# A change to a kernel

A Trainium2 kernel in raw Bass. Each change is traced through the code before it is run; then its result is given, and at the end why.

## The inputs

From the reference program:

~~~python
kernel_name = 'mk_decoder_preln_d1_seqx_r8_05e152'
~~~

The reference program's inputs, by name, type and shape:

~~~text
x: float32 [32, 128, 128]
ctx_1024: float32 [32, 128, 128]
L0_attn_w_qkv: float32 [384, 128]
L0_attn_w_out: float32 [128, 128]
L0_xattn_Wq: float32 [128, 128]
L0_xattn_bq: float32 [128]
L0_xattn_Wk: float32 [128, 128]
L0_xattn_bk: float32 [128]
L0_xattn_Wv: float32 [128, 128]
L0_xattn_bv: float32 [128]
L0_xattn_Wo: float32 [128, 128]
L0_xattn_bo: float32 [128]
L0_ffn_gate_w: float32 [128, 8]
L0_ffn_w1: float32 [8, 128, 512]
L0_ffn_w2: float32 [8, 512, 128]
~~~

## The kernel

This version passes the check below. Parts that the changes do not touch are left out, as marked.

~~~python
import math
import numpy as np
import concourse.bass as bass
from concourse import mybir
P = 128
B = 32
HEADS, HD = 16, 8
BLK = 32
NBLK = P // BLK
G = 4
NG = HEADS // G
WIN = 2 * BLK
PAIRS = HEADS // 2
VC = 2 * HD + 2
SELF_WINDOW, CROSS_WINDOW = 32, 16
# ... lines 16 to 18 left out
E, F, TOPK = 8, 512, 2
FC = F // P
TOKENS = B * P
CAP = TOKENS + P
ROW = P + 4
SLOTS = (TOKENS * TOPK + E * (P - 1)) // P
U = 8
BLOCKS = -(-SLOTS // U) * U
C_IDENT = 0
# ... lines 28 to 31 left out
C_GROUP = C_HEAD + G
C_BEFORE = C_GROUP + NG
C_IOTA = C_BEFORE + P
C_ROWNO = C_IOTA + E
C_REGION = C_ROWNO + 1
C_BLOCKNO = C_REGION + E
C_END = C_BLOCKNO + BLOCKS
KEYS_OF = [(0, None), (0, 1), (2, 1), (2, 3)]
BLOCK_ORDER = (0, 2, 1, 3)
def shape_constants():
# ... lines 42 to 52 left out
    for q in range(P):
        for slot in range(2):
            block = KEYS_OF[q // BLK][slot]
            for k in range(BLK):
                if block is None:
                    own, cross = False, k < min(q + 1, CROSS_WINDOW - 1 - q)
                else:
                    key = block * BLK + k
                    own = key <= q and q - key < SELF_WINDOW
# ... lines 62 to 73 left out
def build(nc, x_in, ctxT_in, consts_in, wself_in, wcross_in, cols_in, rows_in, gate_in, w1_in, w2_in, out, parts=3):
    from contextlib import ExitStack
    F32, BF16, I32, U32 = mybir.dt.float32, mybir.dt.bfloat16, mybir.dt.int32, mybir.dt.uint32
    ALU, ACT, AX = mybir.AluOpType, mybir.ActivationFunctionType, mybir.AxisListType
    ctx = ExitStack()
    with ctx:
        def sb(name, shape, dt=F32):
            return ctx.enter_context(nc.sbuf_tensor(name, shape, dt))
        def pb(name):
            return ctx.enter_context(nc.psum_tensor(name, [P, 512], F32))
        def sem(name):
            return ctx.enter_context(nc.semaphore(name))
        sent = nc.dram_tensor("sent_rows", [(E + 1) * CAP, ROW], F32, kind="Internal").ap()
        results = nc.dram_tensor("expert_results", [TOPK * TOKENS, P], F32, kind="Internal").ap()
        x = sb("x", [P, B * P])
        consts = sb("consts", [P, C_END])
        wself = sb("wself", [P, 6 * P])
        wcross = sb("wcross", [P, 4 * P])
        cols = sb("cols", [P, 2])
        rows = sb("rows", [P, 2 * P])
        gate = sb("gate", [P, E])
        w1 = sb("w1", [P, E * F])
        w2 = sb("w2", [P, E * F])
        ident_bf = sb("ident_bf", [P, P], BF16)
# ... lines 98 to 110 stand in the diff
        turned_sin = sb("turned_sin", [P, 2, P])
        qk = sb("qk", [P, 2, P])
        q_groups = sb("q_groups", [P, NG, P])
# ... lines 114 to 117 left out
        values = sb("values", [P, 2, NBLK, PAIRS, VC])
        inv_sum = sb("inv_sum", [P, PAIRS, 2])
        att = sb("att", [P, P])
        attT = sb("attT", [P, P])
        p_scores = [pb("p_scores0"), pb("p_scores1")]
        p_probsT = [pb("p_probsT0"), pb("p_probsT1")]
# ... lines 124 to 143 stand in the diff
        count_i = sb("count_i", [P, E], I32)
        nblocks_i = sb("nblocks_i", [P, E], I32)
        nblocks = sb("nblocks", [P, E])
        ends = sb("ends", [P, 4, E])
        skip = sb("skip", [P, E])
# ... lines 149 to 155 stand in the diff
        hiddenT = sb("hiddenT", [P, FC, P])
        weighted = sb("weighted", [P, U, P])
        result_at = sb("result_at", [P, U], U32)
        p_gotT, p_hidden, p_hiddenT, p_y = p_misc[:, 0:P], p_scores[0], p_probsT[0], p_att[:, 0:P]
        CH = 4
        back = sb("back", [P, 2, TOPK, CH, P])
        s_x = [sem(f"x_loaded{i}") for i in range(2)]
        s_w = sem("weights_loaded")
        s_moe_w = sem("expert_weights_loaded")
        s_const = sem("constants_made")
        s_zero = sem("buffers_cleared")
        s_ctx = [sem(f"ctx_loaded{i}") for i in range(2)]
        s_stats, s_mv, s_ve, s_rstd = sem("stats_made"), sem("mean_var_made"), sem("var_eps_made"), sem("rstd_made")
        s_xn, s_xTraw, s_xT = sem("xn_made"), sem("xT_in_psum"), sem("xT_made")
        s_bo = sem("bo_added")
        s_qkraw, s_rot, s_qk = sem("qk_in_psum"), sem("rotary_parts"), sem("qk_made")
        s_spread = sem("qk_spread")
        s_scores, s_max, s_shifted = sem("scores_made"), sem("max_made"), sem("scores_shifted")
        s_probs, s_pTraw, s_pT = sem("probs_made"), sem("probsT_in_psum"), sem("probsT_made")
# ... lines 175 to 182 stand in the diff
        s_back = [sem(f"results_sent{i}") for i in range(U)]
        s_gTraw, s_gT, s_up, s_gelu = sem("gotT_in_psum"), sem("gotT_made"), sem("hidden_in_psum"), sem("hidden_made")
        s_hTraw, s_hT, s_down, s_y = sem("hiddenT_in_psum"), sem("hiddenT_made"), sem("y_in_psum"), sem("y_weighted")
        s_read = [sem(f"results_read{i}") for i in range(2)]
        s_plain = sem("waits_standing_alone")
        s_sum, s_out = sem("results_added"), sem("out_written")
        block = ctx.enter_context(nc.Block())
        def cv(at, n):
            return consts[:, at:at + n]
        def x_of(n):
            return x[:, bass.ts(n, P)]
        ident = cv(C_IDENT, P)
        def key_step(j):
            first, second = KEYS_OF[j]
            at = BLOCK_ORDER.index(first)
            return at, (NBLK if second is None else BLOCK_ORDER.index(second)) - at
        def pair_of_blocks(tile, j):
            at, step = key_step(j)
            n = tile.ndim if hasattr(tile, "ndim") else 2
            if n == 2:
                v = tile.rearrange("p (b k) -> p b k", k=BLK)
# ... lines 204 to 218 stand in the diff
            if not isinstance(value, int) or value > 0:
                eng.wait_ge(s, value)
        def plain(eng):
            eng.sem_inc(s_plain, 1)
        @block.sync
        def _(sp):
            xv = x_in.rearrange("b s d -> s b d")
            xs = x[:, :].rearrange("p (b d) -> p b d", d=P)
            sp.dma_start(consts[:, :], consts_in).then_inc(s_w, 16)
# ... lines 228 to 244 left out
            if parts > 2:
# ... lines 246 to 255 left out
                for t in range(B // CH):
                    if t + 1 < B // CH:
                        read(t + 1)
                    sp.wait_ge(s_sum, TOPK * (t + 1))
                    sp.dma_start(ov[:, t * CH:(t + 1) * CH, :], xs[:, t * CH:(t + 1) * CH, :]).then_inc(s_out, 16)
                sp.wait_ge(s_out, 16 * (B // CH))
            if parts < 3:
                sp.wait_ge(s_res, B * parts)
                sp.dma_start(out.rearrange("b s d -> s b d"), x[:, :].rearrange("p (b d) -> p b d", d=P)).then_inc(s_w, 16)
                sp.wait_ge(s_w, 16 * 7)
        def attention(kind):
            base = B * kind
            own = kind == 0
            w = wself if own else wcross
# ... lines 270 to 276 stand in the diff
                    return 2 * h + (c + lead + base)
                if runs(h, c, 1):
                    n = count(1)
                    wait(nc.tensor, s_probs, n)
# ... lines 281 to 284 left out
                    nc.tensor.wait_ge(s_spread, n + 1)
                    for r in range(NG):
                        for j in range(NBLK):
                            out_ = p_scores[r // 2][j * BLK:(j + 1) * BLK, (r % 2) * G * WIN:(r % 2 + 1) * G * WIN]
                            mm = nc.tensor.matmul(out_, q_groups[:, r, j * BLK:(j + 1) * BLK],
                                                  pair_of_blocks(k_heads[:, :, :], j),
                                                  start=False, stop=(r % 2 == 1), skip_group_check=True)
                    mm.then_inc(s_scores, 1)
                if runs(h, c, -1):
                    n = count(-1)
                    nc.tensor.wait_ge(s_att, n + 1)
                    wait(nc.tensor, s_aT, n)
                    wait(nc.tensor, s_res, n)
                    if runs(h, c, 2):
                        nc.tensor.wait_ge(s_xT, count(2) + 1)
                    nc.tensor.transpose(p_attT, att[:, :], ident).then_inc(s_aTraw, 1)
                if runs(h, c, 2):
# ... lines 302 to 307 stand in the diff
                        nc.tensor.matmul(p_qk[:, P:2 * P], wk, xnT[:, (c + 2) % 2, :], start=True, stop=True)
                        nc.tensor.matmul(p_qk[:, 2 * P:3 * P], wqr, q_tokens, start=True, stop=True)
                        nc.tensor.matmul(p_qk[:, 3 * P:4 * P], wkr, xnT[:, (c + 2) % 2, :], start=True, stop=True).then_inc(s_qkraw, 1)
                    else:
                        slot = (c + 2) % 2
                        nc.tensor.matmul(p_qk[:, 0:P], wq, q_tokens, start=True, stop=True)
                        nc.tensor.wait_ge(s_ctx[slot], 16 * h + 16 * ((c + 2) // 2 + 1))
                        nc.tensor.matmul(p_qk[:, P:2 * P], wk, ctxT[:, slot, :], start=True, stop=True).then_inc(s_qkraw, 1)
                if runs(h, c, -1):
# ... lines 317 to 322 stand in the diff
                    wait(nc.tensor, s_pT, n)
                    for m in range(PAIRS):
                        mm = nc.tensor.transpose(p_probsT[m // 4][:, (m % 4) * P:(m % 4 + 1) * P],
                                                 probs[:, m * P:(m + 1) * P], ident)
                    mm.then_inc(s_pTraw, 1)
                if runs(h, c, 1):
                    n = count(1)
                    nc.tensor.wait_ge(s_max, n + 1)
                    for half in range(2):
                        mm = nc.tensor.matmul(p_scores[half][:, :], minus_ident_bf[:, :],
                                              shift[:, half * 8:half * 8 + 8].unsqueeze(2).to_broadcast([P, 8, WIN]),
                                              start=False, stop=True, skip_group_check=True)
                    mm.then_inc(s_shifted, 1)
                if runs(h, c, 3):
                    n = count(3)
# ... lines 338 to 344 stand in the diff
                    src = xnT[:, (c + 2) % 2, :] if own else ctxT[:, (c + 2) % 2, :]
                    for t, j in enumerate((1, 2, 3)):
                        at0, step = key_step(j)
                        for quarter in range(4):
                            pos = at0 + step * (quarter % 2)
                            mm = nc.tensor.matmul(p_v[quarter * BLK:(quarter + 1) * BLK, t * P:(t + 1) * P],
                                                  src[:, pos * BLK:(pos + 1) * BLK], wv, start=True, stop=True)
                    mm.then_inc(s_vraw, 1)
                if runs(h, c, 0):
                    n = count(0)
                    slot = c % 2
# ... lines 356 to 368 stand in the diff
                    n = count(-1)
# ... lines 370 to 375 stand in the diff
                    wait(nc.scalar, s_attraw, n)
                    for half in range(2):
                        a = nc.scalar.copy(probsT[:, 4 * half:4 * half + 4, :],
                                           p_probsT[half][:, :].rearrange("p (m q) -> p m q", q=P))
                    a.then_inc(s_pT, 1)
                if runs(h, c, 1):
                    n = count(1)
                    nc.scalar.wait_ge(s_shifted, n + 1)
                    wait(nc.scalar, s_pTraw, n)
                    for half in range(2):
                        a = nc.scalar.activation(probs[:, half * 512:half * 512 + 512], p_scores[half][:, :], ACT.Exp, scale=SCALE)
                    a.then_inc(s_probs, 1)
                if runs(h, c, 3):
                    n = count(3)
                    nc.scalar.wait_ge(s_xTraw, n + 1)
# ... lines 391 to 399 stand in the diff
                    wait(nc.gpsimd, s_scores, n)
                    nc.gpsimd.tensor_tensor(k_heads[:, :, 0:P], qk[:, 1:2, :].to_broadcast([P, G, P]),
# ... lines 402 to 417 stand in the diff
                    wait(nc.vector, s_shifted, n)
                    for half in range(2):
                        a = nc.vector.tensor_reduce(shift[:, half * 8:half * 8 + 8],
                                                    p_scores[half][:, :].rearrange("p (h k) -> p h k", k=WIN), AX.X, ALU.max)
                    a.then_inc(s_max, 1)
                if runs(h, c, -1):
                    n = count(-1)
                    nc.vector.wait_ge(s_proj, n + 1)
# ... lines 426 to 446 stand in the diff
                    pairs = p_att[:, 0:PAIRS * VC].rearrange("p (m v) -> p m v", v=VC)
                    nc.vector.reciprocal(inv_sum[:, :, :], pairs[:, :, 2 * HD:VC]).then_inc(s_inv, 1)
                    nc.vector.wait_ge(s_inv, n + 1)
                    wait(nc.vector, s_aTraw, n)
                    nc.vector.tensor_tensor(att[:, :].rearrange("p (m t d) -> p m t d", t=2, d=HD),
                                            pairs[:, :, 0:2 * HD].rearrange("p m (t d) -> p m t d", t=2),
                                            inv_sum[:, :, :].unsqueeze(3).to_broadcast([P, PAIRS, 2, HD]), ALU.mult).then_inc(s_att, 1)
                if runs(h, c, 2):
                    n = count(2)
                    slot = (c + 2) % 2
# ... lines 457 to 460 left out
                    for t in range(2):
                        lo = t * WIN
                        for j0, j1, n_rows in ((1, NBLK, WIN), (0, 1, BLK)):
                            src_j = 0 if j0 == 0 else j0 - 1
                            src = p_v[lo:lo + n_rows, src_j * P:(src_j + j1 - j0) * P].rearrange(
                                "p (j m t d) -> p j m t d", m=PAIRS, t=2, d=HD)[:, :, :, t, :]
                            dst = values[lo:lo + n_rows, slot, j0:j1, :, t * HD:(t + 1) * HD]
                            if own:
# ... lines 469 to 602 stand in the diff
            def chain(op):
# ... lines 604 to 611 stand in the diff
            chain(V.tensor_tensor(nblocks[:, :], taken, cv(C_REGION, E), ALU.subtract))
            chain(V.tensor_scalar(count_i[:, :], nblocks[:, :], float(P - 1), None, ALU.add))
            chain(V.tensor_scalar(nblocks_i[:, :], count_i[:, :], 7, None, ALU.arith_shift_right))
            chain(V.tensor_copy(ends[:, 0, :], nblocks_i[:, :]))
            for s_, step in enumerate((1, 2, 4)):
# ... lines 617 to 630 left out
        def expert_steps(eng, step):
            loop_from = U + 1
            turns = (BLOCKS - LEAD - loop_from) // U
            cols = {}
            for c in range(-2, loop_from):
                step(0, c, cols)
            with eng.Fori(0, turns) as h:
                cols = {}
                for c in range(loop_from, loop_from + U):
                    step(h, c, cols)
            cols = {}
# ... lines 642 to 647 left out
        def expert_pe(h, c, cols):
# ... lines 649 to 653 left out
            if block_there(h, c, 0):
                at = col(0)
# ... lines 656 to 660 left out
            if block_there(h, c, -1):
                at = col(-1)
# ... lines 663 to 671 left out
            if block_there(h, c, 0):
                nc.tensor.wait_ge(s_gelu, n + 1)
                wait(nc.tensor, s_hT, n)
                for f in range(FC):
                    mm = nc.tensor.transpose(p_hiddenT[:, f * P:(f + 1) * P], hidden[:, f * P:(f + 1) * P], ident)
                mm.then_inc(s_hTraw, 1)
        def read_rows(h, c, lead, n):
            slot = (c + lead) % U
# ... lines 680 to 698 left out
        def expert_dve(h, c, _):
            n = U * h + c
            if block_there(h, c, -1):
                slot = (c - 1) % U
# ... lines 703 to 712 left out
        def expert_pool(h, c, _):
            n = U * h + c
            if block_there(h, c, -1):
                slot = (c - 1) % U
                nc.gpsimd.wait_ge(s_y, n)
                plain(nc.gpsimd)
                nc.gpsimd.indirect_dma_start(out=results, out_offset=bass.IndirectOffsetOnAxis(ap=result_at[:, slot:slot + 1], axis=0),
                                             in_=weighted[:, slot, :], in_offset=None,
                                             bounds_check=TOPK * TOKENS - 1, oob_is_err=False).then_inc(s_back[slot], 16)
        kinds = [attention(0), attention(1)]
        @block.tensor
        def _(pe):
            pe.wait_ge(s_w, 16 * 6)
# ... lines 726 to 745 stand in the diff
                act.wait_ge(s_padsent, 16 * (E + 1))
                expert_steps(act, expert_act)
        @block.gpsimd
        def _(pool):
            nc.gpsimd.memset(k_heads[:, :, :], 0.0).then_inc(s_zero, 1)
            pool.wait_ge(s_w, 16 * 6)
# ... lines 752 to 760 stand in the diff
                                                 in_=pad_row[:, :], in_offset=None).then_inc(s_padsent, 16)
                expert_steps(pool, expert_pool)
        @block.vector
        def _(dve):
            dve.wait_ge(s_w, 16 * 6)
            nc.vector.tensor_copy(ident_bf[:, :], ident).then_inc(s_const, 1)
            nc.vector.tensor_scalar(minus_ident_bf[:, :], ident, -1.0, None, ALU.mult).then_inc(s_const, 1)
            nc.vector.tensor_copy(masks_bf[:, :], cv(C_MASKS, 2 * WIN)).then_inc(s_const, 1)
            nc.vector.memset(eps[:, :], EPS).then_inc(s_const, 1)
            nc.vector.memset(minus_half[:, :], -0.5).then_inc(s_const, 1)
            nc.vector.memset(ones[:, :], 1.0).then_inc(s_const, 1)
            nc.vector.memset(values[:, :, :, :, :], 0.0).then_inc(s_zero, 1)
            dve.wait_ge(s_zero, 2)
# ... lines 774 to 794 stand in the diff
                    dve.wait_ge(s_read[t % 2], 32 * (t // 2 + 1))
                    for k in range(TOPK):
                        part = x[:, t * CH * P:(t + 1) * CH * P].rearrange("p (b d) -> p b d", d=P)
                        if k:
                            dve.wait_ge(s_sum, TOPK * t + k)
                        nc.vector.tensor_tensor(part, part, back[:, t % 2, k, :, :], ALU.add).then_inc(s_sum, 1)
# ... lines 801 to 829 left out
~~~

## The check

Each version is built for the chip and then run in the instruction-level simulator with its race detector on. The run must end, and the outputs must be finite and agree with the reference within bounds. A version can fail by a data race, a semaphore race, a deadlock, NaN or inf, wrong values, a read of memory that it has not written, or a refusal by the build. The simulator fills memory that was never written with NaN and refuses most reads of bytes that still belong to an earlier tile.

## Change 1, to the kernel above

~~~diff
--- before.py
+++ after.py
@@ -98,13 +98,13 @@
         minus_ident_bf = sb("minus_ident_bf", [P, P], BF16)
         masks_bf = sb("masks_bf", [P, 2 * WIN], BF16)
         ones = sb("ones", [P, P])
-        stats = sb("stats", [P, 6])
-        mean_var = sb("mean_var", [P, 2])
+        stats = sb("stats", [P, 2, 6])
+        mean_var = sb("mean_var", [P, 2, 2])
         eps = sb("eps", [P, 1])
         minus_half = sb("minus_half", [P, 1])
-        var_eps = sb("var_eps", [P, 1])
-        rstd = sb("rstd", [P, 1])
-        xn = sb("xn", [P, P])
+        var_eps = sb("var_eps", [P, 2])
+        rstd = sb("rstd", [P, 2])
+        xn = sb("xn", [P, 2, P])
         xnT = sb("xnT", [P, 2, P])
         ctxT = sb("ctxT", [P, 2, P])
         turned_cos = sb("turned_cos", [P, 2, P])
@@ -124,20 +124,21 @@
         p_qk, p_v, p_att, p_misc = pb("p_qk"), pb("p_v"), pb("p_att"), pb("p_misc")
         p_xT, p_attT, p_proj = p_misc[:, 0:P], p_misc[:, P:2 * P], p_misc[:, 2 * P:3 * P]
         row = sb("row", [P, 2, TOPK, ROW])
-        xT_gate = sb("xT_gate", [P, P])
-        logits = sb("logits", [P, E])
-        top = sb("top", [P, 8])
-        top_at = sb("top_at", [P, 8], U32)
-        top_atf = sb("top_atf", [P, TOPK])
-        ratio = sb("ratio", [P, 1])
-        ratio1 = sb("ratio1", [P, 1])
-        onehot = sb("onehot", [P, TOPK, E])
-        begin = sb("begin", [P, 3, E])
-        place = sb("place", [P, TOPK, E])
-        mine = sb("mine", [P, TOPK, E])
-        slot_f = sb("slot_f", [P, TOPK])
+        xn3 = sb("xn3", [P, 2, P])
+        x3T = sb("x3T", [P, P])
+        logits = sb("logits", [P, 2, E])
+        top = sb("top", [P, 2, 8])
+        top_at = sb("top_at", [P, 2, 8], U32)
+        top_atf = sb("top_atf", [P, 2, TOPK])
+        ratio = sb("ratio", [P, 2, 1])
+        ratio1 = sb("ratio1", [P, 2, 1])
+        onehot = sb("onehot", [P, 2 * TOPK, E])
+        begin = sb("begin", [P, E])
+        place = sb("place", [P, 2 * TOPK, E])
+        mine = sb("mine", [P, 2 * TOPK, E])
+        slot_f = sb("slot_f", [P, 2 * TOPK])
         slot_u = sb("slot_u", [P, 2, TOPK], U32)
-        result_no = sb("result_no", [P, 2])
+        result_no = sb("result_no", [P, 2, TOPK])
         pad_row = sb("pad_row", [P, ROW])
         pad_f = sb("pad_f", [P, E + 1])
         pad_u = sb("pad_u", [P, E + 1], U32)
@@ -149,7 +150,8 @@
         past = sb("past", [P, BLOCKS, E])
         block_f = sb("block_f", [P, 2, BLOCKS])
         block_tab = sb("block_tab", [P, 2, BLOCKS], I32)
-        p_logits, p_place, p_total = p_v[:, 0:E], p_att[:, 0:16], p_att[:, 16:32]
+        p_x3T = p_qk[:, 3 * P:4 * P]
+        p_logits, p_place, p_total = p_att[:, 160:160 + 2 * E], p_att[:, 192:192 + 2 * TOPK * E], p_att[:, 256:256 + E]
         got = sb("got", [P, U, ROW])
         gotT = sb("gotT", [P, P])
         hidden = sb("hidden", [P, F])
@@ -175,8 +177,10 @@
         s_vraw, s_v = sem("v_in_psum"), sem("v_made")
         s_attraw, s_inv, s_att = sem("att_in_psum"), sem("sums_inverted"), sem("att_made")
         s_aTraw, s_aT, s_proj, s_res = sem("attT_in_psum"), sem("attT_made"), sem("proj_in_psum"), sem("x_updated")
-        s_twin, s_gate, s_route, s_ratio = sem("row_twin_made"), sem("gate_in_psum"), sem("route_steps"), sem("ratio_made")
-        s_onehot, s_placed, s_slot = sem("onehot_made"), sem("places_in_psum"), sem("slots_made")
+        s_ln, s_st3, s_xn3, s_x3Traw, s_x3T = sem("norm_steps"), sem("stats3_made"), sem("xn3_made"), sem("x3T_in_psum"), sem("x3T_made")
+        s_rows, s_gate, s_ratio = sem("rows_filled"), sem("gate_in_psum"), sem("ratio_made")
+        s_choose, s_onehot, s_placed = sem("choosing_steps"), sem("onehot_made"), sem("places_in_psum")
+        s_place, s_slot, s_begun = sem("placing_steps"), sem("slots_made"), sem("begin_moved")
         s_sent = [sem(f"rows_sent{i}") for i in range(2)]
         s_pads, s_padsent, s_table, s_tab = sem("pads_made"), sem("pads_sent"), sem("table_steps"), sem("table_made")
         s_got = [sem(f"rows_got{i}") for i in range(U)]
@@ -204,15 +208,18 @@
                 return v[:, at:at + step + 1:step, :]
             v = tile.rearrange("p h (b k) -> p h b k", k=BLK)
             return v[:, :, at:at + step + 1:step, :]
-        FIRST, LOOP_FROM, LOOP_PAIRS = -4, 2, (B - 6) // 2
-        def steps(eng, step):
-            for c in range(FIRST, LOOP_FROM):
-                step(0, c, 0 <= c + 3 < B)
-            with eng.Fori(0, LOOP_PAIRS) as h:
-                step(h, LOOP_FROM, True)
-                step(h, LOOP_FROM + 1, True)
-            for c in range(LOOP_FROM + 2 * LOOP_PAIRS, B + 1):
-                step(0, c, False)
+        FIRST = -4
+        SPAN = [(2, B), (8, B + 4)]
+        def steps(eng, kind, step):
+            loop_from, last = SPAN[kind]
+            pairs = (B - 4 - loop_from) // 2
+            for c in range(FIRST, loop_from):
+                step(0, c)
+            with eng.Fori(0, pairs) as h:
+                step(h, loop_from)
+                step(h, loop_from + 1)
+            for c in range(loop_from + 2 * pairs, last + 1):
+                step(0, c)
         def runs(h, c, lead):
             return not isinstance(h, int) or 0 <= c + lead < B
         def wait(eng, s, value):
@@ -270,7 +277,7 @@
             wq, wqr, wk, wkr, wv, wo = (
                 [w[:, i * P:(i + 1) * P] for i in range(6)] if own
                 else [w[:, 0:P], None, w[:, P:2 * P], None, w[:, 2 * P:3 * P], w[:, 3 * P:4 * P]])
-            def pe_step(h, c, _):
+            def pe_step(h, c):
                 def at(lead):
                     return 2 * h + (c + lead)
                 def count(lead):
@@ -302,6 +309,8 @@
                     n = count(2)
                     nc.tensor.wait_ge(s_xT, n + 1)
                     wait(nc.tensor, s_qk, n)
+                    if not own and runs(h, c, -3):
+                        nc.tensor.wait_ge(s_x3T, at(-3) + 1)
                     q_tokens = xnT[:, (c + 2) % 2, :].rearrange("p (lo hi k) -> p hi lo k", lo=2, k=BLK)
                     if own:
                         nc.tensor.matmul(p_qk[:, 0:P], wq, q_tokens, start=True, stop=True)
@@ -317,6 +326,8 @@
                     n = count(-1)
                     nc.tensor.wait_ge(s_aT, n + 1)
                     nc.tensor.matmul(p_proj, attT[:, :], wo, start=True, stop=True).then_inc(s_proj, 1)
+                if not own:
+                    route_pe(h, c)
                 if runs(h, c, 0):
                     n = count(0)
                     nc.tensor.wait_ge(s_probs, n + 1)
@@ -338,7 +349,14 @@
                     nc.tensor.wait_ge(s_xn, n + 1)
                     wait(nc.tensor, s_xT, n)
                     wait(nc.tensor, s_res, count(0) if runs(h, c, -1) else 0)
-                    nc.tensor.transpose(p_xT, xn[:, :], ident).then_inc(s_xTraw, 1)
+                    nc.tensor.transpose(p_xT, xn[:, (c + 3) % 2, :], ident).then_inc(s_xTraw, 1)
+                if not own and runs(h, c, -2):
+                    n = at(-2)
+                    nc.tensor.wait_ge(s_xn3, n + 1)
+                    wait(nc.tensor, s_x3T, n)
+                    if runs(h, c, 2):
+                        nc.tensor.wait_ge(s_qk, count(2) + 1)
+                    nc.tensor.transpose(p_x3T, xn3[:, c % 2, :], ident).then_inc(s_x3Traw, 1)
                 if runs(h, c, 2):
                     n = count(2)
                     wait(nc.tensor, s_v, n)
@@ -356,13 +374,15 @@
                     nc.tensor.wait_ge(s_pT, n + 1)
                     nc.tensor.wait_ge(s_v, n + 1)
                     wait(nc.tensor, s_att, n)
+                    if not own:
+                        route_bank(nc.tensor, h, c)
                     for m in range(PAIRS):
                         for j in range(NBLK):
                             mm = nc.tensor.matmul(p_att[j * BLK:(j + 1) * BLK, m * VC:(m + 1) * VC],
                                                   probsT[:, m, j * BLK:(j + 1) * BLK], values[:, slot, j, m, :],
                                                   start=True, stop=True)
                     mm.then_inc(s_attraw, 1)
-            def act_step(h, c, _):
+            def act_step(h, c):
                 def count(lead):
                     return 2 * h + (c + lead + base)
                 if runs(h, c, -1):
@@ -370,6 +390,12 @@
                     nc.scalar.wait_ge(s_aTraw, n + 1)
                     wait(nc.scalar, s_proj, n)
                     nc.scalar.copy(attT[:, :], p_attT).then_inc(s_aT, 1)
+                if not own and runs(h, c, 2):
+                    n = count(2)
+                    nc.scalar.wait_ge(s_qkraw, n + 1)
+                    wait(nc.scalar, s_spread, n)
+                    nc.scalar.activation(qk[:, 1, :], p_qk[:, P:2 * P], ACT.Identity, bias=cols[:, 1:2])
+                    nc.scalar.activation(qk[:, 0, :], p_qk[:, 0:P], ACT.Identity, bias=cols[:, 0:1]).then_inc(s_qk, 1)
                 if runs(h, c, 0):
                     n = count(0)
                     nc.scalar.wait_ge(s_pTraw, n + 1)
@@ -391,9 +417,22 @@
                     wait(nc.scalar, s_vraw, n - 1)
                     nc.scalar.copy(xnT[:, (c + 3) % 2, :].rearrange("p (lo hi k) -> p lo hi k", lo=2, k=BLK),
                                    p_xT.rearrange("p (hi lo k) -> p lo hi k", lo=2, k=BLK)).then_inc(s_xT, 1)
-            def pool_step(h, c, _):
+                if not own:
+                    fill_rows(h, c)
+                    route_act(h, c)
+                    ratio_act(h, c)
+            def pool_step(h, c):
                 def count(lead):
                     return 2 * h + (c + lead + base)
+                if runs(h, c, 4) or (not own and runs(h, c, -2)):
+                    n = count(4)
+                    both = 1 if own else 2
+                    nc.gpsimd.wait_ge(s_mv, n + 1)
+                    wait(nc.gpsimd, s_ln, n)
+                    nc.gpsimd.tensor_tensor(var_eps[:, 0:both], mean_var[:, 0:both, 1:2].squeeze(2) if both == 1 else mean_var[:, :, 1],
+                                            eps[:, 0:1].to_broadcast([P, both]), ALU.add).then_inc(s_ve, 1)
+                    nc.gpsimd.wait_ge(s_ve, n + 1)
+                    nc.gpsimd.tensor_tensor(rstd[:, 0:both], var_eps[:, 0:both], minus_half[:, 0:1].to_broadcast([P, both]), ALU.pow).then_inc(s_rstd, 1)
                 if runs(h, c, 2):
                     n = count(2)
                     nc.gpsimd.wait_ge(s_qk, n + 1)
@@ -402,16 +441,34 @@
                                             cv(C_HEAD, G).unsqueeze(2).to_broadcast([P, G, P]), ALU.mult)
                     nc.gpsimd.tensor_tensor(q_groups[:, :, :], qk[:, 0:1, :].to_broadcast([P, NG, P]),
                                             cv(C_GROUP, NG).unsqueeze(2).to_broadcast([P, NG, P]), ALU.mult).then_inc(s_spread, 1)
-                if runs(h, c, 4):
-                    pool_rstd(count(4))
-                    if not own:
-                        nc.gpsimd.wait_ge(s_xn, count(4) + 1)
-                        nc.gpsimd.tensor_tensor(x_of(2 * h + (c + 4)), x_of(2 * h + (c + 4)), rows[:, P:2 * P], ALU.add).then_inc(s_bo, 1)
-            def dve_step(h, c, _):
+                if not own and runs(h, c, 4):
+                    nc.gpsimd.wait_ge(s_ln, count(4) + 1)
+                    nc.gpsimd.tensor_tensor(x_of(2 * h + (c + 4)), x_of(2 * h + (c + 4)), rows[:, P:2 * P], ALU.add).then_inc(s_bo, 1)
+                if not own:
+                    route_pool(h, c)
+            def dve_step(h, c):
                 def at(lead):
                     return 2 * h + (c + lead)
                 def count(lead):
                     return 2 * h + (c + lead + base)
+                norm_now, norm3_now = runs(h, c, 4), not own and runs(h, c, -2)
+                if norm_now or norm3_now:
+                    n = count(4)
+                    wait(nc.vector, s_rstd, n)
+                    if norm_now:
+                        nc.vector.bn_stats(stats[:, 0, :], x_of(at(4))).then_inc(s_stats, 1)
+                    if norm3_now:
+                        nc.vector.wait_ge(s_res, count(-2) + 1)
+                        nc.vector.bn_stats(stats[:, 1, :], x_of(at(-2))).then_inc(s_st3, 1)
+                    if norm_now:
+                        nc.vector.wait_ge(s_stats, n + 1)
+                        plain(nc.vector)
+                        a = nc.vector.bn_aggr(mean_var[:, 0, :], stats[:, 0, :])
+                    if norm3_now:
+                        nc.vector.wait_ge(s_st3, at(-2) + 1)
+                        plain(nc.vector)
+                        a = nc.vector.bn_aggr(mean_var[:, 1, :], stats[:, 1, :])
+                    a.then_inc(s_mv, 1)
                 if runs(h, c, 1):
                     n = count(1)
                     nc.vector.wait_ge(s_scores, n + 1)
@@ -426,21 +483,29 @@
                     if not own:
                         nc.vector.wait_ge(s_bo, n - base + 1)
                     nc.vector.tensor_tensor(x_of(at(-1)), x_of(at(-1)), p_proj, ALU.add).then_inc(s_res, 1)
-                if runs(h, c, 2):
+                if own and runs(h, c, 2):
                     n = count(2)
                     nc.vector.wait_ge(s_qkraw, n + 1)
                     wait(nc.vector, s_spread, n)
-                    if own:
+                    if True:
                         pq = p_qk[:, :].rearrange("p (t f k) -> p t f k", t=2, f=2)
                         nc.vector.tensor_tensor(turned_cos[:, :, :], pq[:, 0], cv(C_COS, 2 * P).rearrange("p (f k) -> p f k", f=2), ALU.mult)
                         nc.vector.tensor_tensor(turned_sin[:, :, :], pq[:, 1], cv(C_SIN, 2 * P).rearrange("p (f k) -> p f k", f=2), ALU.mult).then_inc(s_rot, 1)
                         nc.vector.wait_ge(s_rot, n + 1)
                         nc.vector.tensor_tensor(qk[:, :, :], turned_cos[:, :, :], turned_sin[:, :, :], ALU.add).then_inc(s_qk, 1)
-                    else:
-                        nc.vector.tensor_scalar(qk[:, 0, :], p_qk[:, 0:P], cols[:, 0:1], None, ALU.add)
-                        nc.vector.tensor_scalar(qk[:, 1, :], p_qk[:, P:2 * P], cols[:, 1:2], None, ALU.add).then_inc(s_qk, 1)
-                if runs(h, c, 4):
-                    dve_stats(at(4), count(4))
+                if norm_now or norm3_now:
+                    n = count(4)
+                    nc.vector.wait_ge(s_rstd, n + 1)
+                    nc.vector.wait_ge(s_mv, n + 1)
+                    if norm3_now:
+                        wait(nc.vector, s_rows, at(-2) - 1)
+                        a = nc.vector.tensor_scalar(xn3[:, c % 2, :], x_of(at(-2)), mean_var[:, 1, 0:1], rstd[:, 1:2],
+                                                    ALU.subtract, ALU.mult).then_inc(s_xn3, 1)
+                    if norm_now:
+                        wait(nc.vector, s_xTraw, n - 1)
+                        a = nc.vector.tensor_scalar(xn[:, c % 2, :], x_of(at(4)), mean_var[:, 0, 0:1], rstd[:, 0:1],
+                                                    ALU.subtract, ALU.mult).then_inc(s_xn, 1)
+                    nc.vector.sem_inc(s_ln, 1)
                 if runs(h, c, 0):
                     n = count(0)
                     nc.vector.wait_ge(s_attraw, n + 1)
@@ -469,134 +534,136 @@
                                 a = nc.vector.tensor_copy(dst, src)
                             else:
                                 bv = rows[lo:lo + n_rows, 0:P].rearrange("p (m t d) -> p m t d", t=2, d=HD)[:, :, t, :]
-                                for j in range(j1 - j0):
-                                    a = nc.vector.tensor_tensor(dst[:, j], src[:, j], bv, ALU.add)
+                                a = nc.vector.tensor_tensor(dst, src, bv.unsqueeze(1).to_broadcast([n_rows, j1 - j0, PAIRS, HD]), ALU.add)
                     a.then_inc(s_v, 1)
-                if runs(h, c, 4):
-                    n = count(4)
-                    dve_normalise(at(4), n, xn[:, :])
+                if not own:
+                    route_dve(h, c)
             return pe_step, act_step, pool_step, dve_step
         def n_is_first(n):
             return isinstance(n, int) and n == 0
-        def pool_rstd(n):
-            nc.gpsimd.wait_ge(s_mv, n + 1)
-            wait(nc.gpsimd, s_xn, n)
-            nc.gpsimd.tensor_tensor(var_eps[:, :], mean_var[:, 1:2], eps[:, :], ALU.add).then_inc(s_ve, 1)
-            nc.gpsimd.wait_ge(s_ve, n + 1)
-            nc.gpsimd.tensor_tensor(rstd[:, :], var_eps[:, :], minus_half[:, :], ALU.pow).then_inc(s_rstd, 1)
-        def dve_stats(at, n):
-            nc.vector.bn_stats(stats[:, :], x_of(at)).then_inc(s_stats, 1)
-            nc.vector.wait_ge(s_stats, n + 1)
-            plain(nc.vector)
-            nc.vector.bn_aggr(mean_var[:, :], stats[:, :]).then_inc(s_mv, 1)
-        def dve_normalise(at, n, dst):
-            nc.vector.wait_ge(s_rstd, n + 1)
-            nc.vector.wait_ge(s_mv, n + 1)
-            wait(nc.vector, s_xTraw, n)
-            nc.vector.tensor_scalar(dst, x_of(at), mean_var[:, 0:1], rstd[:, 0:1], ALU.subtract, ALU.mult).then_inc(s_xn, 1)
-        ROUTE_STEPS = 14
-        def route_steps(eng, step):
-            step(0, -1)
-            step(0, 0)
-            with eng.Fori(0, (B - 2) // 2) as h:
-                step(h, 1)
-                step(h, 2)
-            step(0, B - 1)
-        def there(h, c, lead):
-            return not isinstance(h, int) or 0 <= c + lead < B
-        RBASE = 2 * B
+        CHOOSE_STEPS, PLACE_STEPS = 6, 8
+        def choosing(h, c):
+            if c % 2 == 0 and runs(h, c, -4):
+                return True, h + (c - 4) // 2
+            return False, None
+        def placing(h, c):
+            if c % 2 == 1 and runs(h, c, -5):
+                return True, h + (c - 5) // 2
+            return False, None
         def route_pe(h, c):
-            n = 2 * h + c
-            if there(h, c, 0):
-                nc.tensor.wait_ge(s_xT, n + (RBASE - B + 1) + B)
-                wait(nc.tensor, s_route, ROUTE_STEPS * n - (ROUTE_STEPS - 1))
-                nc.tensor.matmul(p_logits, xT_gate[:, :], gate[:, :], start=True, stop=True).then_inc(s_gate, 1)
-            if there(h, c, 1):
-                m = n + 1 + RBASE
-                nc.tensor.wait_ge(s_xn, m + 1)
-                wait(nc.tensor, s_xT, m)
-                nc.tensor.transpose(p_xT, row[:, (c + 1) % 2, 0, 0:P], ident).then_inc(s_xTraw, 1)
-            if there(h, c, 0):
-                nc.tensor.wait_ge(s_onehot, n + 1)
-                wait(nc.tensor, s_slot, n)
-                flat = onehot[:, :, :].rearrange("p k e -> p (k e)")
-                nc.tensor.matmul(p_place, cv(C_BEFORE, P), flat, start=True, stop=True)
-                nc.tensor.matmul(p_total, ones[:, :], flat, start=True, stop=True).then_inc(s_placed, 1)
+            n = 2 * h + (c - 3)
+            if runs(h, c, -3):
+                nc.tensor.wait_ge(s_x3T, n + 1)
+                if c % 2 == 0:
+                    wait(nc.tensor, s_begun, h + (c - 4) // 2)
+                else:
+                    wait(nc.tensor, s_choose, CHOOSE_STEPS * (h + (c - 5) // 2) + 1)
+                t = (c - 3) % 2
+                nc.tensor.matmul(p_logits[:, t * E:(t + 1) * E], x3T[:, :], gate[:, :], start=True, stop=True).then_inc(s_gate, 1)
+            now, pair = placing(h, c)
+            if now:
+                nc.tensor.wait_ge(s_onehot, pair + 1)
+                for g in range(2 * TOPK):
+                    for before in range(g + 1):
+                        nc.tensor.matmul(p_place[:, g * E:(g + 1) * E], cv(C_BEFORE, P) if before == g else ones[:, :], onehot[:, before, :],
+                                         start=(before == 0), stop=(before == g))
+                for g in range(2 * TOPK):
+                    mm = nc.tensor.matmul(p_total, ones[:, :], onehot[:, g, :], start=(g == 0), stop=(g == 2 * TOPK - 1))
+                mm.then_inc(s_placed, 1)
+        def route_bank(eng, h, c):
+            now, pair = choosing(h, c)
+            if now:
+                eng.wait_ge(s_choose, CHOOSE_STEPS * pair + 1)
+            now, pair = placing(h, c)
+            if now:
+                eng.wait_ge(s_begun, pair + 1)
         def route_act(h, c):
-            n = 2 * h + c
-            if there(h, c, 1):
-                m = n + 1
-                slot = (c + 1) % 2
-                nc.scalar.wait_ge(s_xTraw, m + RBASE + 1)
-                wait(nc.scalar, s_gate, m)
-                nc.scalar.copy(xT_gate[:, :], p_xT).then_inc(s_xT, 1)
-                nc.scalar.copy(row[:, slot, 1, 0:P], row[:, slot, 0, 0:P]).then_inc(s_twin, 1)
-            if there(h, c, 0):
-                nc.scalar.wait_ge(s_route, ROUTE_STEPS * n + 2)
-                wait(nc.scalar, s_route, ROUTE_STEPS * n - ROUTE_STEPS + 9)
-                nc.scalar.activation(ratio[:, :], top[:, 0:1], ACT.Exp, bias=top[:, 1:2], scale=-1.0).then_inc(s_ratio, 1)
+            if runs(h, c, -2):
+                n = 2 * h + (c - 2)
+                nc.scalar.wait_ge(s_x3Traw, n + 1)
+                wait(nc.scalar, s_gate, n)
+                nc.scalar.copy(x3T[:, :], p_x3T).then_inc(s_x3T, 1)
+        def fill_rows(h, c):
+            if runs(h, c, -4):
+                n = 2 * h + (c - 4)
+                t = c % 2
+                if not isinstance(h, int) or c - 4 >= 2:
+                    nc.scalar.wait_ge(s_sent[t], 32 * h + 32 * ((c - 4) // 2))
+                nc.scalar.wait_ge(s_xn3, n + 1)
+                nc.scalar.copy(row[:, t, :, 0:P], xn3[:, t:t + 1, :].to_broadcast([P, TOPK, P])).then_inc(s_rows, 1)
+        def ratio_act(h, c):
+            now, pair = choosing(h, c)
+            if now:
+                nc.scalar.wait_ge(s_choose, CHOOSE_STEPS * pair + 3)
+                wait(nc.scalar, s_place, PLACE_STEPS * pair - PLACE_STEPS + 3)
+                for t in range(2):
+                    a = nc.scalar.activation(ratio[:, t, :], top[:, t, 0:1], ACT.Exp, bias=top[:, t, 1:2], scale=-1.0)
+                a.then_inc(s_ratio, 1)
         def route_pool(h, c):
-            n = 2 * h + c
-            if there(h, c, 1):
-                pool_rstd(n + 1 + RBASE)
-            if there(h, c, 0):
-                slot = c % 2
-                nc.gpsimd.wait_ge(s_slot, n + 1)
-                nc.gpsimd.wait_ge(s_twin, n + 1)
+            if runs(h, c, -5):
+                t = (c - 5) % 2
+                nc.gpsimd.wait_ge(s_slot, h + (c - 5) // 2 + 1)
+                nc.gpsimd.wait_ge(s_rows, 2 * h + (c - 5) + 1)
                 plain(nc.gpsimd)
                 for k in range(TOPK):
-                    nc.gpsimd.indirect_dma_start(out=sent, out_offset=bass.IndirectOffsetOnAxis(ap=slot_u[:, slot, k:k + 1], axis=0),
-                                                 in_=row[:, slot, k, :], in_offset=None).then_inc(s_sent[slot], 16)
+                    nc.gpsimd.indirect_dma_start(out=sent, out_offset=bass.IndirectOffsetOnAxis(ap=slot_u[:, t, k:k + 1], axis=0),
+                                                 in_=row[:, t, k, :], in_offset=None).then_inc(s_sent[t], 16)
         def route_dve(h, c):
-            n = 2 * h + c
             V = nc.vector
-            if there(h, c, 1):
-                if not isinstance(h, int) or c + 1 >= 2:
-                    V.wait_ge(s_sent[(c + 1) % 2], 32 * h + 32 * ((c + 1) // 2))
-                dve_stats(n + 1, n + 1 + RBASE)
-                dve_normalise(n + 1, n + 1 + RBASE, row[:, (c + 1) % 2, 0, 0:P])
-            if there(h, c, 0):
-                slot = c % 2
-                def done(op, j):
-                    op.then_inc(s_route, 1)
+            now, pair = choosing(h, c)
+            if now:
+                def done(op):
+                    op.then_inc(s_choose, 1)
                 def needs(j):
-                    V.wait_ge(s_route, ROUTE_STEPS * n + j)
-                V.wait_ge(s_gate, n + 1)
-                done(V.tensor_copy(logits[:, :], p_logits), 1)
+                    V.wait_ge(s_choose, CHOOSE_STEPS * pair + j)
+                V.wait_ge(s_gate, 2 * pair + 2)
+                done(V.tensor_copy(logits[:, :, :], p_logits.rearrange("p (t e) -> p t e", t=2)))
                 needs(1)
-                wait(V, s_ratio, n)
+                wait(V, s_ratio, pair)
                 plain(V)
-                done(V.max(top[:, :], logits[:, :]), 2)
+                done(V.max(top[:, 0, :], logits[:, 0, :]))
+                done(V.max(top[:, 1, :], logits[:, 1, :]))
+                needs(3)
+                plain(V)
+                done(V.max_index(top_at[:, 0, :], top[:, 0, :], logits[:, 0, :]))
+                done(V.max_index(top_at[:, 1, :], top[:, 1, :], logits[:, 1, :]))
+                needs(5)
+                done(V.tensor_copy(top_atf[:, :, :], top_at[:, :, 0:TOPK]))
+                needs(6)
+                wait(V, s_placed, pair)
+                V.tensor_tensor(onehot[:, :, :], cv(C_IOTA, E).unsqueeze(1).to_broadcast([P, 2 * TOPK, E]),
+                                top_atf[:, :, :].rearrange("p t k -> p (t k)").unsqueeze(2).to_broadcast([P, 2 * TOPK, E]),
+                                ALU.is_equal).then_inc(s_onehot, 1)
+            now, pair = placing(h, c)
+            if now:
+                def done(op):
+                    op.then_inc(s_place, 1)
+                def needs(j):
+                    V.wait_ge(s_place, PLACE_STEPS * pair + j)
+                V.wait_ge(s_ratio, pair + 1)
+                done(V.tensor_scalar(ratio1[:, :, :], ratio[:, :, :], 1.0, None, ALU.add))
+                if not isinstance(h, int) or c - 5 >= 2:
+                    for t in range(2):
+                        V.wait_ge(s_sent[t], 32 * h + 32 * ((c - 5) // 2))
+                needs(1)
+                done(V.reciprocal(row[:, :, 0, P:P + 1], ratio1[:, :, :]))
                 needs(2)
-                plain(V)
-                done(V.max_index(top_at[:, :], top[:, :], logits[:, :]), 3)
-                needs(3)
-                done(V.tensor_copy(top_atf[:, :], top_at[:, 0:TOPK]), 4)
+                done(V.tensor_tensor(row[:, :, 1, P:P + 1], row[:, :, 0, P:P + 1], ratio[:, :, :], ALU.mult))
+                V.wait_ge(s_placed, pair + 1)
+                V.wait_ge(s_onehot, pair + 1)
+                wait(V, s_begun, pair)
+                done(V.tensor_tensor(place[:, :, :], begin[:, :].unsqueeze(1).to_broadcast([P, 2 * TOPK, E]),
+                                     p_place.rearrange("p (g e) -> p g e", e=E), ALU.add))
+                V.tensor_tensor(begin[:, :], begin[:, :], p_total, ALU.add).then_inc(s_begun, 1)
                 needs(4)
-                wait(V, s_placed, n)
-                V.tensor_scalar(onehot[:, 0, :], cv(C_IOTA, E), top_atf[:, 0:1], None, ALU.is_equal)
-                V.tensor_scalar(onehot[:, 1, :], cv(C_IOTA, E), top_atf[:, 1:2], None, ALU.is_equal).then_inc(s_onehot, 1)
-                V.wait_ge(s_ratio, n + 1)
-                done(V.tensor_scalar(ratio1[:, :], ratio[:, :], 1.0, None, ALU.add), 5)
+                done(V.tensor_tensor(mine[:, :, :], place[:, :, :], onehot[:, :, :], ALU.mult))
+                done(V.tensor_copy(row[:, :, :, P + 1:P + 2].squeeze(3), result_no[:, :, :]))
                 needs(5)
-                done(V.reciprocal(row[:, slot, 0, P:P + 1], ratio1[:, :]), 6)
+                done(V.tensor_reduce(slot_f[:, :], mine[:, :, :], AX.X, ALU.add))
                 needs(6)
-                done(V.tensor_tensor(row[:, slot, 1, P:P + 1], row[:, slot, 0, P:P + 1], ratio[:, :], ALU.mult), 7)
-                done(V.tensor_copy(row[:, slot, :, P + 1:P + 2], result_no[:, :].unsqueeze(2)), 8)
+                done(V.tensor_scalar(result_no[:, :, :], result_no[:, :, :], float(2 * P), None, ALU.add))
                 needs(8)
-                done(V.tensor_scalar(result_no[:, :], result_no[:, :], float(P), None, ALU.add), 9)
-                V.wait_ge(s_placed, n + 1)
-                V.wait_ge(s_onehot, n + 1)
-                done(V.tensor_tensor(begin[:, 1, :], begin[:, 0, :], p_total[:, 0:E], ALU.add), 10)
-                needs(10)
-                done(V.tensor_tensor(place[:, :, :], begin[:, 0:TOPK, :], p_place.rearrange("p (k e) -> p k e", e=E), ALU.add), 11)
-                needs(11)
-                done(V.tensor_tensor(mine[:, :, :], place[:, :, :], onehot[:, :, :], ALU.mult), 12)
-                done(V.tensor_tensor(begin[:, 0, :], begin[:, 1, :], p_total[:, E:2 * E], ALU.add), 13)
-                needs(13)
-                done(V.tensor_reduce(slot_f[:, :], mine[:, :, :], AX.X, ALU.add), 14)
-                needs(14)
-                V.tensor_copy(slot_u[:, slot, :], slot_f[:, :]).then_inc(s_slot, 1)
+                V.tensor_copy(slot_u[:, :, :].rearrange("p t k -> p (t k)"), slot_f[:, :]).then_inc(s_slot, 1)
         def route_table():
             V = nc.vector
             count = [0]
@@ -604,8 +671,8 @@
                 op.then_inc(s_table, 1)
                 count[0] += 1
                 V.wait_ge(s_table, count[0])
-            taken = begin[:, 0, :]
-            V.wait_ge(s_slot, B)
+            taken = begin[:, :]
+            V.wait_ge(s_begun, B // 2)
             chain(V.tensor_scalar(pad_f[:, 0:E], taken, consts[:, C_ROWNO:C_ROWNO + 1], None, ALU.add))
             chain(V.tensor_scalar(pad_f[:, E:E + 1], consts[:, C_ROWNO:C_ROWNO + 1], float(E * CAP), None, ALU.add))
             V.tensor_copy(pad_u[:, :], pad_f[:, :]).then_inc(s_pads, 1)
@@ -726,20 +793,17 @@
             pe.wait_ge(s_const, 6)
             pe.wait_ge(s_zero, 4)
             for k in range(min(parts, 2)):
-                steps(pe, kinds[k][0])
+                steps(pe, k, kinds[k][0])
             if parts > 2:
-                pe.wait_ge(s_res, 2 * B)
-                route_steps(pe, route_pe)
-                pe.wait_ge(s_slot, B)
+                pe.wait_ge(s_slot, B // 2)
                 pe.wait_ge(s_moe_w, 32)
                 pe.wait_ge(s_tab, 1)
                 expert_steps(pe, expert_pe)
         @block.scalar
         def _(act):
             for k in range(min(parts, 2)):
-                steps(act, kinds[k][1])
+                steps(act, k, kinds[k][1])
             if parts > 2:
-                route_steps(act, route_act)
                 act.wait_ge(s_tab, 1)
                 for slot in range(2):
                     act.wait_ge(s_sent[slot], 16 * TOPK * B // 2)
@@ -752,9 +816,8 @@
             pool.wait_ge(s_const, 6)
             pool.wait_ge(s_zero, 4)
             for k in range(min(parts, 2)):
-                steps(pool, kinds[k][2])
+                steps(pool, k, kinds[k][2])
             if parts > 2:
-                route_steps(pool, route_pool)
                 pool.wait_ge(s_pads, 2)
                 for e in range(E + 1):
                     nc.gpsimd.indirect_dma_start(out=sent, out_offset=bass.IndirectOffsetOnAxis(ap=pad_u[:, e:e + 1], axis=0),
@@ -774,21 +837,22 @@
             every = values[:, :, :, :, :].rearrange("p s j m v -> p (s j m) v")
             nc.vector.memset(every[0:WIN, :, 2 * HD:2 * HD + 1], 1.0).then_inc(s_zero, 1)
             nc.vector.memset(every[WIN:P, :, 2 * HD + 1:VC], 1.0).then_inc(s_zero, 1)
+            nc.vector.memset(mean_var[:, :, :], 1.0)
+            nc.vector.memset(row[:, :, :, P + 2:ROW], 0.0)
+            nc.vector.memset(pad_row[:, :], 0.0).then_inc(s_pads, 1)
+            nc.vector.tensor_copy(begin[:, :], cv(C_REGION, E)).then_inc(s_const, 1)
+            rowno = consts[:, C_ROWNO:C_ROWNO + 1]
+            for t in range(2):
+                for k in range(TOPK):
+                    nc.vector.tensor_scalar(result_no[:, t, k:k + 1], rowno, float(k * TOKENS + t * P), None, ALU.add).then_inc(s_const, 1)
+            dve.wait_ge(s_pads, 1)
+            nc.vector.tensor_scalar(pad_row[:, P + 1:P + 2], rowno, float(TOPK * TOKENS), None, ALU.add).then_inc(s_const, 1)
+            dve.wait_ge(s_const, 12)
             dve.wait_ge(s_x[0], 16)
             dve.wait_ge(s_x[1], 64)
             for k in range(min(parts, 2)):
-                steps(dve, kinds[k][3])
+                steps(dve, k, kinds[k][3])
             if parts > 2:
-                nc.vector.memset(row[:, :, :, P + 2:ROW], 0.0)
-                nc.vector.memset(pad_row[:, :], 0.0).then_inc(s_pads, 1)
-                nc.vector.tensor_copy(begin[:, 0, :], cv(C_REGION, E)).then_inc(s_const, 1)
-                nc.vector.tensor_copy(result_no[:, 0:1], consts[:, C_ROWNO:C_ROWNO + 1]).then_inc(s_const, 1)
-                nc.vector.tensor_scalar(result_no[:, 1:2], consts[:, C_ROWNO:C_ROWNO + 1], float(TOKENS), None, ALU.add).then_inc(s_const, 1)
-                nc.vector.wait_ge(s_pads, 1)
-                nc.vector.tensor_scalar(pad_row[:, P + 1:P + 2], consts[:, C_ROWNO:C_ROWNO + 1], float(TOPK * TOKENS), None, ALU.add).then_inc(s_const, 1)
-                dve.wait_ge(s_const, 10)
-                dve.wait_ge(s_res, 2 * B)
-                route_steps(dve, route_dve)
                 route_table()
                 expert_steps(dve, expert_dve)
                 for t in range(B // CH):
~~~

### Trace

1. The diff in order.
- Allocations: `stats`, `mean_var`, `var_eps`, `rstd`, `xn` gain a second half. The routing tiles become pair-sized. `xn3` and `x3T` are new.
- PSUM views: `p_x3T` is `p_qk` columns 384:512. `p_logits`, `p_place` and `p_total` are `p_att` columns 160:176, 192:224 and 256:264.
- Semaphores: `s_ln`, `s_st3`, `s_xn3`, `s_x3Traw`, `s_x3T`, `s_rows`, `s_choose`, `s_place`, `s_begun` are new, and `s_twin` and `s_route` go.
- `steps` takes a kind. SPAN is (2, B) or (8, B + 4).
- PE: routing is inserted before lead 0, the x3 transpose after lead 3, and `route_bank` before the attention matmuls.
- ACT: the cross q/k bias moves here, with `fill_rows`, `route_act` and `ratio_act`.
- Pool: the rstd work moves to the front, and the row sends go last.
- DVE: the statistics go first, normalising sits before lead 0, and `route_dve` goes last.
- The separate routing phase goes, and its setup moves ahead of the loops.

2. Loop ranges, with B = 32. Kind 0: c = -4..1, then 13 trips of c = 2, 3, then c = 28..32. Kind 1: c = -4..7, then (32-4-8)//2 = 10 trips of c = 8, 9, then c = 28..36. A middle trip h = 5, c = 8 is logical step 18. In the static tail, `runs(0, c, lead)` is exact. In the kind 1 loop the steps run 8..27, so every lead from -5 to 4 names a token from 3 to 31. In range.

3. Does setup cover its reads? `s_const` gets 6 + 1 (`begin`) + 4 (`result_no`) + 1 (`pad_row` column) = 12, and DVE waits for 12. `mean_var` is set to 1.0 in both halves, so Pool's two-wide `ALU.add` in kind 1 reads written bytes before the first norm3. At c = -4 that memset is an older DVE instruction than the `bn_aggr` that raises `s_mv`, and VectorE is strict FIFO.

4. PSUM bits in `p_att`. Attention outputs use columns 0:144, logits 160:176, place 192:224, total 256:264. Nothing overlaps. The place group for g runs its `before` matmuls consecutively, so no other `start` clears its bits midway. The Trainium skill's PSUM page states that `first_mm` clears bits and not data, so logits of token t = 0 survive the matmul for t = 1.

5. Does the x3 transpose meet ACT in the `p_qk` bank? PE waits `s_qk, count(2) + 1` first, which ACT raises after both bias reads. The next step's projection waits `s_x3T, at(-3) + 1`, which at step c + 1 is c - 1, the count raised by ACT's copy of token c - 2. Both directions are closed.

6. Does the logits matmul meet DVE's attention reads? At step c, PE's lead -1 block has already waited `s_att, n + 1` for token c - 1, before `route_pe`. For c = 33 and up no attention reads remain. Closed.

7. `nc.vector.sem_inc(s_ln, 1)` stands alone after the normalising `tensor_scalar`. Pool waits only `s_ln, count(4) + 1` before it overwrites `x_of(c + 4)` with the bias added, where the old code waited `s_xn`. The PSUM page warns that an increment on a sequencer-only instruction is no completion signal. If this `sem_inc` is of that kind, the read of x by `xn` can still be in flight. This is a possible race from kind 1, c = -4. How the instruction is lowered is not printed, so it stays open. For `rstd`, Pool's next wait on `s_mv` comes from a later DVE instruction and does close it.

8. Now `route_bank`. PE at lead 0, kind 1:
`wait(nc.tensor, s_att, n)`, then `route_bank(nc.tensor, h, c)`, then the matmuls and `mm.then_inc(s_attraw, 1)`.
`choosing(0, 4)`: 4 is even and `runs(0, 4, -4)` holds, so pair = 0. PE runs `eng.wait_ge(s_choose, CHOOSE_STEPS * pair + 1)`, that is `s_choose >= 1`. At c = 0 and 2 `runs(h, c, -4)` is false. At c = 1 and 3 `placing` is false. So the first such wait is at c = 4.

9. Who raises `s_choose` to 1? Only `done(...)` in the choosing branch of `route_dve`, first on the copy out of `p_logits`, at the DVE step whose `choosing` is true. That is DVE's own c = 4; at c < 4 it does nothing. Its data need `s_gate >= 2` is met: PE's `route_pe` gives tokens 0 and 1 at c = 3 and 4, before lead 0. The data is ready.

10. Does DVE reach that copy? Its order inside c = 4 is statistics, max, residual, normalising, lead 0, lead 2, then `route_dve(h, c)` at the very end after `a.then_inc(s_v, 1)`. Lead 0 holds `nc.vector.wait_ge(s_attraw, n + 1)` with n = count(0) = 4 + 32 = 36, so it needs 37.

11. How far has `s_attraw` come? Kind 0 gave 32, and kind 1 steps 0..3 gave 4, total 36. Increment 37 is on PE's attention matmuls of c = 4, behind the wait of step 8. Could another instruction supply either count? `s_attraw` has the single site in PE lead 0, and `s_choose` only `done`. PE waits for DVE's copy and DVE waits for PE's matmuls, each queue in order. The cycle is closed on every schedule.

12. The same form recurs for placing: at c = 5 PE would wait `s_begun >= 1` ahead of attention, while DVE raises it in `route_dve` after `s_attraw`. The middle trip h = 5, c = 8 repeats it with pair 7 (`s_choose >= 43`). At c = 32..36 `runs(h, c, 0)` is false and the wait is absent, but that point is not reached.

13. Other engines at c = 4 cannot help: ACT's `ratio_act` waits `s_choose >= 3`, and Pool's sends begin at c = 5 and need `s_slot`.

14. Ranking: the PE/DVE cycle at kind 1, c = 4 is certain. The bare `s_ln` increment before the bias add is earlier but only possible, depending on how it is treated. The forecast is that the run stops with PE on `s_choose` and DVE on `s_attraw`.

Verdict before the run: it deadlocks (chance of passing: 3 in 100).

### Result

The version failed with a data race.

~~~text
RaceCondition: Single-core race (core 0)
WRITE(x) without proper synchronization with prior op READ(x) which is DVE instruction #501, but this WRITE is only synchronized with DVE instructions through #500.
Prior Instruction I-5949 : DVE TensorScalarPtr wait:S[xT_in_psum]>=31 out=[dt.float32@xn_set:[[256, 128], [1, 128]]] in=[dt.float32@x_set:[[4096, 128], [1, 128]], dt.float32@mean_var_set:[[4, 128], [1, 1]], dt.float32@rstd_set:[[2, 128], [1, 1]]] op0=AluOpType.subtract reverse0=False op1=AluOpType.mult reverse1=False apply_transpose=False is_tensor_scalar_addr=False is_scalar_tensor_tensor=False is_tensor_tensor_scan=False negate_second_output=False  update:S[xn_made]++1
Current Instruction I-5089 :  PL TensorTensor wait:S[norm_steps]>=33 out=[dt.float32@x_set:[[4096, 128], [1, 128]]] in=[dt.float32@x_set:[[4096, 128], [1, 128]], dt.float32@rows_set+128:[[256, 128], [1, 128]]] op=AluOpType.add  update:S[bo_added]++1
~~~

## Trying a fix

Step 7 found it: Pool I-5089's norm_steps>=33 does not cover DVE I-5949 (#501), which still reads x; coverage ends at #500. s_xn completes with that read. Steps 8 to 12's cycle also needs mending: the bank guard must name step c - 1.

~~~diff
--- before.py
+++ after.py
@@ -376,5 +376,5 @@
                     wait(nc.tensor, s_att, n)
                     if not own:
-                        route_bank(nc.tensor, h, c)
+                        route_bank(nc.tensor, h, c - 1)
                     for m in range(PAIRS):
                         for j in range(NBLK):
@@ -443,5 +443,5 @@
                                             cv(C_GROUP, NG).unsqueeze(2).to_broadcast([P, NG, P]), ALU.mult).then_inc(s_spread, 1)
                 if not own and runs(h, c, 4):
-                    nc.gpsimd.wait_ge(s_ln, count(4) + 1)
+                    nc.gpsimd.wait_ge(s_xn, count(4) + 1)
                     nc.gpsimd.tensor_tensor(x_of(2 * h + (c + 4)), x_of(2 * h + (c + 4)), rows[:, P:2 * P], ALU.add).then_inc(s_bo, 1)
                 if not own:
~~~

At kind 1, c = -4, s_xn >= 33 is raised by the reading instruction itself. The shifted guard waits at c = 5 for s_choose >= 1 and at c = 6 for s_begun >= 1, both from the DVE step before, so no cycle remains while p_att reads stay guarded. The bare s_ln wait left for rstd is backed by s_mv. The main risk is a further hidden race or a wrong count in the merged routing or the omitted expert lines. Chance of passing: 77 in 100.

The patched version failed with a data race.

~~~text
RaceCondition: Single-core race (core 0)
WRITE(begin) without proper synchronization with prior op READ(begin) which is DVE instruction #614, but this WRITE is only synchronized with DVE instructions through #612.
Prior Instruction I-6209 : DVE TensorTensor wait:S[onehot_made]>=1 out=[dt.float32@place_set:[[32, 128], [1, 32]]] in=[dt.float32@begin_set:[[8, 128], [0, 4], [1, 8]], dt.float32@p_att_set+192:[[512, 128], [1, 32]]] op=AluOpType.add  update:S[placing_steps]++1
Current Instruction I-6210 : DVE TensorTensor out=[dt.float32@begin_set:[[8, 128], [1, 8]]] in=[dt.float32@begin_set:[[8, 128], [1, 8]], dt.float32@p_att_set+256:[[512, 128], [1, 8]]] op=AluOpType.add  update:S[begin_moved]++1
~~~

### A second try, on top of the first

The first fault is gone, and so is the cycle at c = 4: the run now reaches the placing branch at c = 5, where a race that they hid shows. Prior I-6209, DVE #614, reads `begin` to make `place` and raises placing_steps. Current I-6210 writes `begin`, with no wait between, and is synchronized only through #612. The change put the update of `begin` straight behind its read; the old code built the sum in another row and wrote row 0 only after needs(11), which covered the read. `place` is the fourth done, so s_place >= 8 * pair + 4 is the wait that the write lacks. The printed needs(4) stands just below it; moved above, it still guards `mine`. The other short-distance overwrites in the two branches already have such waits, among them result_no behind needs(6).

~~~diff
--- before.py
+++ after.py
@@ -655,6 +655,6 @@
                 done(V.tensor_tensor(place[:, :, :], begin[:, :].unsqueeze(1).to_broadcast([P, 2 * TOPK, E]),
                                      p_place.rearrange("p (g e) -> p g e", e=E), ALU.add))
+                needs(4)
                 V.tensor_tensor(begin[:, :], begin[:, :], p_total, ALU.add).then_inc(s_begun, 1)
-                needs(4)
                 done(V.tensor_tensor(mine[:, :, :], place[:, :, :], onehot[:, :, :], ALU.mult))
                 done(V.tensor_copy(row[:, :, :, P + 1:P + 2].squeeze(3), result_no[:, :, :]))
~~~

The read of `begin` completes with the fourth s_place increment, so the moved wait orders it before the write. That increment belongs to an earlier DVE instruction, so no cycle or count changes, and of what `needs(4)` covers, `mine` needs only `place`. Later pairs already wait on s_begun before reading. What remains is a further hidden fault after c = 5, in the row sends, the loop hand-over or the omitted expert lines, which printed counts make less likely. Chance of passing: 80 in 100.

The patched version passed the check.

The pass confirms the combined patch; the patched version was not run on a chip. It cures both races: the reader's own `s_xn` frees `x`, and `needs(4)` separates the read of `begin` from its write. The guard moved to `c - 1`, which no run tested alone, adds no order. Try 1's "must name step c - 1" is false: `route_pe` already waits for those `s_choose` and `s_begun` counts, so the call could go. Nothing of the change is given up.

## Why change 1 failed

The rule that decides the first race is in the Trainium skill's PSUM page: semaphore ops run on the sequencer, which waits for earlier instructions to be dispatched, not completed. Before the change, Pool's bias add waited on `s_xn`, raised by the reading instruction itself. A chip would be exposed too: Pool may overwrite `x` while DVE still reads it.

The second race has another rule: between two compute instructions of VectorE the checker does not take program order as covering a write behind a read. The write needs an explicit drain or a wait, direct or through another engine, on a count that the reader, or a later compute instruction of that engine, raises. No run shows that a chip would go wrong on `begin`; the checker's report is the evidence for this race.

The trace in hindsight. Step 7 found the exact pair, wait and place, then left it open: "How the instruction is lowered is not printed, so it stays open." The PSUM page it cites names "sem ops" among sequencer-only instructions, and a bare `sem_inc` is a semaphore op. That settled it. Step 14 then ranked it "earlier but only possible" below a later fault. The race stands at c = -4, the deadlock at c = 4, so the race is met first.

The cycle of steps 8 to 11 recounts correctly (`s_choose >= 1` against `s_attraw` 37) and follows from the printed queue orders, but no run shows it: both first edits went in together. The patched version does not have it, because PE's guard now asks only for what DVE made in the step before. Step 7's closing of `rstd` by the next `s_mv` holds, and the patched version still relies on it.

The trace did not name the race on `begin` at c = 5, where the placing branch reads the tile and overwrites it in the next instruction. Step 1's "The routing tiles become pair-sized" is false for `begin`, which shrinks from three rows to one, and so passes over the change that makes the update in place. It could show only once the earlier race and the cycle were out of the way.

To carry over. When a change replaces a semaphore raised by the reading instruction with a standalone `sem_inc` behind it, check every wait that frees that instruction's operands: with no wait that covers the reader and no drain between the two, the bare increment does not show its completion. When it turns a two-buffer update into one in place, look for a wait between the last read and the write, on one engine too. Rank faults by the step at which each is met.
